# Splitting the last unit's ReLU between the Scalar and Vector engines, and reordering the Vector engine's tail

A Trainium2 kernel in raw Bass, reviewed for correctness before it was run.

## The reference

~~~python
import numpy as np
import jax
import jax.numpy as jnp
def _softmax(x, axis=-1):
    return jax.nn.softmax(x, axis=axis)
def _gelu(x):
    return jax.nn.gelu(x, approximate=True)
def _silu(x):
    return jax.nn.silu(x)
def _sigmoid(x):
    return jax.nn.sigmoid(x)
def _layernorm(x, axis=-1, eps=1e-05):
    m = jnp.mean(x, axis=axis, keepdims=True)
    v = jnp.var(x, axis=axis, keepdims=True)
    return (x - m) / jnp.sqrt(v + eps)
def _scatter_add(tgt, idx, src, axis=0):
    return tgt.at[idx].add(src)
def _segment_sum(src, seg, n):
    return jax.ops.segment_sum(src, seg, n)
kernel_name = 'mk_rec_standalone_d1_rec_r8_1fd4c3'
def setup_inputs(seed: int=0):
    np.random.seed(seed)
    _w = jnp.asarray
    def _rec_inputs():
        import jax
        import jax.numpy as jnp
        _rk = jax.random.key(seed)
        r_candidate_features = -0.000928989 + 1.00043 * jax.random.normal(jax.random.fold_in(_rk, 1), (512, 128), jnp.float32)
        r_history_features = -7.74141e-05 + 0.99993 * jax.random.normal(jax.random.fold_in(_rk, 2), (512, 200, 128), jnp.float32)
        r_history_length = jax.random.randint(jax.random.fold_in(_rk, 3), (512,), 1, 201, jnp.int32)
        return (r_candidate_features, r_history_features, r_history_length)
    r_candidate_features, r_history_features, r_history_length = _rec_inputs()
    def _L0_rec_setup():
        import jax, jax.numpy as jnp
        import numpy as np
        B, S, F, E, A = (1024, 200, 128, 64, 64)
        H1, H2, H3 = (128, 64, 32)
        EPS = 1e-05
        def _bn(x, g, be, m, v):
            return (x - m) * jax.lax.rsqrt(v + EPS) * g + be
        key = jax.random.key(seed)
        ks = jax.random.split(key, 24)
        w = lambda k, shape: jax.random.normal(k, shape, dtype=jnp.float32) * 0.05
        inp = {'candidate_features': jax.random.normal(ks[0], (B, F), dtype=jnp.float32), 'history_features': jax.random.normal(ks[1], (B, S, F), dtype=jnp.float32), 'history_length': jax.random.randint(ks[2], (B,), 1, S + 1, dtype=jnp.int32), 'Wi': w(ks[3], (F, E)), 'bi': jnp.zeros((E,), jnp.float32), 'Wq': w(ks[4], (E, A)), 'Wk': w(ks[5], (E, A)), 'Wv': w(ks[6], (A,)), 'W1': w(ks[7], (3 * E, H1)), 'b1': jnp.zeros((H1,), jnp.float32), 'g1': jnp.ones((H1,), jnp.float32), 'be1': jnp.zeros((H1,), jnp.float32), 'm1': w(ks[8], (H1,)), 'v1': jax.random.uniform(ks[9], (H1,), jnp.float32, 0.5, 1.5), 'W2': w(ks[10], (H1, H2)), 'b2': jnp.zeros((H2,), jnp.float32), 'g2': jnp.ones((H2,), jnp.float32), 'be2': jnp.zeros((H2,), jnp.float32), 'm2': w(ks[11], (H2,)), 'v2': jax.random.uniform(ks[12], (H2,), jnp.float32, 0.5, 1.5), 'W3': w(ks[13], (H2, H3)), 'b3': jnp.zeros((H3,), jnp.float32), 'g3': jnp.ones((H3,), jnp.float32), 'be3': jnp.zeros((H3,), jnp.float32), 'm3': w(ks[14], (H3,)), 'v3': jax.random.uniform(ks[15], (H3,), jnp.float32, 0.5, 1.5), 'Wo': w(ks[16], (H3, 1)), 'bo': jnp.zeros((1,), jnp.float32)}
        return inp
    _L0_rec_all = _L0_rec_setup()
    _L0_rec_in = {k: v for k, v in _L0_rec_all.items() if k in ('Wi', 'bi', 'Wq', 'Wk', 'Wv', 'W1', 'b1', 'g1', 'be1', 'm1', 'v1', 'W2', 'b2', 'g2', 'be2', 'm2', 'v2', 'W3', 'b3', 'g3', 'be3', 'm3', 'v3', 'Wo', 'bo')}
    del _L0_rec_all
    return {'r_candidate_features': r_candidate_features, 'r_history_features': r_history_features, 'r_history_length': r_history_length, 'L0_rec_Wi': _L0_rec_in['Wi'], 'L0_rec_bi': _L0_rec_in['bi'], 'L0_rec_Wq': _L0_rec_in['Wq'], 'L0_rec_Wk': _L0_rec_in['Wk'], 'L0_rec_Wv': _L0_rec_in['Wv'], 'L0_rec_W1': _L0_rec_in['W1'], 'L0_rec_b1': _L0_rec_in['b1'], 'L0_rec_g1': _L0_rec_in['g1'], 'L0_rec_be1': _L0_rec_in['be1'], 'L0_rec_m1': _L0_rec_in['m1'], 'L0_rec_v1': _L0_rec_in['v1'], 'L0_rec_W2': _L0_rec_in['W2'], 'L0_rec_b2': _L0_rec_in['b2'], 'L0_rec_g2': _L0_rec_in['g2'], 'L0_rec_be2': _L0_rec_in['be2'], 'L0_rec_m2': _L0_rec_in['m2'], 'L0_rec_v2': _L0_rec_in['v2'], 'L0_rec_W3': _L0_rec_in['W3'], 'L0_rec_b3': _L0_rec_in['b3'], 'L0_rec_g3': _L0_rec_in['g3'], 'L0_rec_be3': _L0_rec_in['be3'], 'L0_rec_m3': _L0_rec_in['m3'], 'L0_rec_v3': _L0_rec_in['v3'], 'L0_rec_Wo': _L0_rec_in['Wo'], 'L0_rec_bo': _L0_rec_in['bo']}
def reference(r_candidate_features, r_history_features, r_history_length, L0_rec_Wi, L0_rec_bi, L0_rec_Wq, L0_rec_Wk, L0_rec_Wv, L0_rec_W1, L0_rec_b1, L0_rec_g1, L0_rec_be1, L0_rec_m1, L0_rec_v1, L0_rec_W2, L0_rec_b2, L0_rec_g2, L0_rec_be2, L0_rec_m2, L0_rec_v2, L0_rec_W3, L0_rec_b3, L0_rec_g3, L0_rec_be3, L0_rec_m3, L0_rec_v3, L0_rec_Wo, L0_rec_bo):
    import jax
    import jax.numpy as jnp
    def _L0_rec_ref(candidate_features, history_features, history_length, Wi, bi, Wq, Wk, Wv, W1, b1, g1, be1, m1, v1, W2, b2, g2, be2, m2, v2, W3, b3, g3, be3, m3, v3, Wo, bo):
        import jax, jax.numpy as jnp
        import numpy as np
        B, S, F, E, A = (1024, 200, 128, 64, 64)
        H1, H2, H3 = (128, 64, 32)
        EPS = 1e-05
        def _bn(x, g, be, m, v):
            return (x - m) * jax.lax.rsqrt(v + EPS) * g + be
        cand = candidate_features @ Wi + bi
        hist = history_features @ Wi + bi
        qh = cand @ Wq
        kh = hist @ Wk
        hidden = jax.nn.relu(qh[:, None, :] + kh)
        scores = hidden @ Wv
        seq = jnp.arange(hist.shape[1])
        mask = seq[None, :] < history_length[:, None]
        scores = jnp.where(mask, scores, -1000000000.0)
        attn = jax.nn.softmax(scores, axis=1)
        interest = jnp.einsum('bs,bse->be', attn, hist)
        lens = history_length[:, None].astype(hist.dtype)
        avg = jnp.sum(hist * mask[:, :, None], axis=1) / lens
        x = jnp.concatenate([interest, cand, avg], axis=1)
        x = jax.nn.relu(_bn(x @ W1 + b1, g1, be1, m1, v1))
        x = jax.nn.relu(_bn(x @ W2 + b2, g2, be2, m2, v2))
        x = jax.nn.relu(_bn(x @ W3 + b3, g3, be3, m3, v3))
        logits = x @ Wo + bo
        return jax.nn.sigmoid(logits)[:, 0]
    y = _L0_rec_ref(r_candidate_features, r_history_features, r_history_length, L0_rec_Wi, L0_rec_bi, L0_rec_Wq, L0_rec_Wk, L0_rec_Wv, L0_rec_W1, L0_rec_b1, L0_rec_g1, L0_rec_be1, L0_rec_m1, L0_rec_v1, L0_rec_W2, L0_rec_b2, L0_rec_g2, L0_rec_be2, L0_rec_m2, L0_rec_v2, L0_rec_W3, L0_rec_b3, L0_rec_g3, L0_rec_be3, L0_rec_m3, L0_rec_v3, L0_rec_Wo, L0_rec_bo)
    return y
_drawn_inputs = setup_inputs
def setup_inputs(seed=0):
    import zlib
    import numpy as np
    out = dict(_drawn_inputs(seed))
    spreads = {'L0_rec_bi': (0.0, 0.8),
     'L0_rec_b1': (0.0, 2.0),
     'L0_rec_g1': (1.0, 0.6),
     'L0_rec_be1': (0.0, 0.8),
     'L0_rec_b2': (0.0, 2.0),
     'L0_rec_g2': (1.0, 0.6),
     'L0_rec_be2': (0.0, 2.0),
     'L0_rec_b3': (0.0, 2.0),
     'L0_rec_g3': (1.0, 0.6),
     'L0_rec_be3': (0.0, 2.0)}
    factors = {'r_candidate_features': 8.0,
     'r_history_features': 8.0,
     'L0_rec_Wi': 8.0,
     'L0_rec_Wq': 8.0,
     'L0_rec_Wk': 8.0,
     'L0_rec_Wv': 8.0,
     'L0_rec_W1': 8.0,
     'L0_rec_m1': 37.767,
     'L0_rec_v1': 8.0,
     'L0_rec_W2': 8.0,
     'L0_rec_m2': 64.0,
     'L0_rec_v2': 8.0,
     'L0_rec_W3': 8.0,
     'L0_rec_m3': 64.0,
     'L0_rec_v3': 8.0,
     'L0_rec_Wo': 3.724}
    for name, (base, spread) in spreads.items():
        noise = np.random.default_rng([zlib.crc32(name.encode()), seed]).standard_normal(out[name].shape)
        drawn = base * np.exp(spread * noise) if base else spread * noise
        out[name] = jnp.asarray(drawn.astype(out[name].dtype))
    for name, factor in factors.items():
        out[name] = (out[name] * factor).astype(out[name].dtype)
    return out
~~~

## The kernel before

This version passed the check below.

~~~python
from contextlib import ExitStack
import concourse.bass as bass
from concourse import mybir
F32 = mybir.dt.float32
BF16 = mybir.dt.bfloat16
I32 = mybir.dt.int32
ALU = mybir.AluOpType
ACT = mybir.ActivationFunctionType
USERS, SEQ, FEAT, EMB = 512, 200, 128, 64
HID1, HID2, HID3 = 128, 64, 32
BN_EPS = 1e-05
MASKED = -1e30
HALF = USERS // 2
QUADS = HALF // 2
QCOLS = 2 * SEQ
UNITS = QUADS // 2
SB_QUADS = 8
SB_UNITS = SB_QUADS // 2
UNIT_PAIRS = 4
SB_START = (*range(0, UNITS - SB_UNITS, SB_UNITS), UNITS - 4, UNITS - 2, UNITS)
SUPERBLOCKS = len(SB_START) - 1
LAST = SUPERBLOCKS - 1
LOAD_SLOTS = 6
KEPT_SLOTS = 20
HID_SLOTS = 2 * SB_QUADS
DELAY = 7
SCORE_AT = SB_UNITS + 1
SCORED_IN = {SB_START[j] + SCORE_AT: j for j in range(LAST - 1)}
WARMUPS = 8
MORE_WARMUPS = 4
GAP_WARMUPS = 2
COPIES = 3
TILE_ROWS = 8
FREE_AT = UNITS - DELAY
PART_UNITS = FREE_AT
MLP_PARTS = (slice(0, UNIT_PAIRS * PART_UNITS), slice(UNIT_PAIRS * PART_UNITS, HALF))
PARAM_COLS = {}
_at = 0
for _name, _width in (("wi", EMB), ("wiT", FEAT), ("wk2", 2 * EMB), ("wq2", 2 * EMB), ("bi", 1), ("wv", 1),
                      ("keep1", 1), ("keep2", 1), ("row", 1), ("w1", 3 * HID1), ("w2", HID2), ("w3", EMB), ("wo", EMB),
                      ("bo", 1), ("b", 3), ("g", 3), ("be", 3), ("m", 3), ("v", 3)):
    PARAM_COLS[_name] = (_at, _width)
    _at += _width
PARAMS = _at
EARLY = PARAM_COLS["w1"][0]
def build(nc, hist_dram, cand_dram, params_dram, lens_dram, out_dram):
    with ExitStack() as ctx:
        def sb(name, shape, dt=F32):
            return ctx.enter_context(nc.sbuf_tensor(name, shape, dt))
        def psum(name, shape):
            return ctx.enter_context(nc.psum_tensor(name, shape, F32))
        def sem(name):
            return ctx.enter_context(nc.semaphore(name))
        params = sb("params", [128, PARAMS])
        def param(name, rows=slice(0, 128)):
            at, width = PARAM_COLS[name]
            return params[rows, at:at + width]
        def key_weights(h):
            at = PARAM_COLS["wk2"][0]
            return params[64 * h:64 * h + 64, at:at + EMB]
        history = sb("history", [128, LOAD_SLOTS, 2, 4, SEQ])
        candT = sb("candT", [128, 2, QUADS, 2])
        row_item = sb("row_item", [128, 2 * TILE_ROWS, EMB])
        warmup = sb("warmup", [128, QCOLS], BF16)
        lens_raw = sb("lens_raw", [128, HALF + SUPERBLOCKS], I32)
        lens = sb("lens", [128, HALF + SUPERBLOCKS])
        pair_len = lens[:, 0:HALF]
        row_len = lens[:, HALF:HALF + SUPERBLOCKS]
        folded = sb("folded", [128, EMB])
        wv_rows = sb("wv_rows", [128, 2, 4, 32])
        cand = sb("cand", [128, HALF])
        query_bias = sb("query_bias", [128, 1])
        query = sb("query", [128, HALF])
        item = sb("item", [128, SEQ])
        spread = sb("spread", [128, 2 * TILE_ROWS, EMB], BF16)
        hidden = sb("hidden", [128, HID_SLOTS, 2, SEQ])
        kept = sb("kept", [128, KEPT_SLOTS, 2, SEQ])
        scratch = sb("scratch", [128, 2, 2, SEQ])
        mask_bias = sb("mask_bias", [128, 2, SEQ])
        scores = sb("scores", [128, 2, SEQ])
        neg_max = sb("neg_max", [128, 2])
        weights = sb("weights", [128, 2, SEQ])
        weight_sum = sb("weight_sum", [128, 2])
        inv_sum = sb("inv_sum", [128, 2])
        part_a = sb("part_a", [128, SEQ], BF16)
        part_b = sb("part_b", [128, SEQ], BF16)
        attn = sb("attn", [128, SEQ])
        rest = sb("rest", [128, SEQ])
        parts = sb("parts", [128, 2, SEQ], BF16)
        hist_sum = sb("hist_sum", [128, HALF])
        attended = sb("attended", [128, HALF])
        bias_columns = sb("bias_columns", [128, HALF])
        average = sb("average", [128, HALF])
        inv_len = sb("inv_len", [128, HALF])
        count = sb("count", [128, HALF])
        bn_scale = sb("bn_scale", [128, 3])
        bn_shift = sb("bn_shift", [128, 3])
        bn_power = sb("bn_power", [128, 3])
        x1 = sb("x1", [HID1, 2, HALF])
        x2 = sb("x2", [128, HALF])
        x3 = sb("x3", [128, HALF])
        table_loader = sb("table_loader", [1, 1])
        result = sb("result", [128, HALF])
        hist_ps = psum("hist_ps", [128, 2, 512])
        key_ps = psum("key_ps", [128, 2, 512])
        score_ps = psum("score_ps", [128, 2, 512])
        attn_ps = psum("attn_ps", [128, 2, 512])
        w1 = param("w1").rearrange("p (c n) -> p c n", c=3)
        z1 = hist_ps[:, :, 0:HALF]
        z2, z3, z4 = (score_ps[:, j % 2, 0:HALF] for j in (LAST - 1, LAST - 1, LAST))
        def superblock(unit):
            j = sum(start <= unit for start in SB_START) - 1
            return j, unit - SB_START[j]
        def attn_banks(unit):
            return key_ps if unit > FREE_AT and (unit - FREE_AT) % 2 == 1 else attn_ps
        def key_banks(unit):
            return hist_ps if unit == UNITS - 1 else key_ps
        warmup_cleared = sem("warmup_cleared")
        early_landed = sem("early_landed")
        late_landed = sem("late_landed")
        cand_landed = sem("cand_landed")
        lens_landed = sem("lens_landed")
        batch_landed = [sem(f"batch_landed{i}") for i in range(LOAD_SLOTS)]
        first_quad_landed = sem("first_quad_landed")
        item_made = sem("item_made")
        row_item_made = sem("row_item_made")
        spread_made = sem("spread_made")
        wv_steps = sem("wv_steps")
        wv_ready = sem("wv_ready")
        lens_ready = sem("lens_ready")
        folded_product = sem("folded_product")
        folded_ready = sem("folded_ready")
        bias_product = sem("bias_product")
        bias_ready = sem("bias_ready")
        query_product = sem("query_product")
        query_ready = sem("query_ready")
        cand_product = sem("cand_product")
        cand_ready = sem("cand_ready")
        hist_ready = sem("hist_ready")
        masked_summed = sem("masked_summed")
        key_ready = sem("key_ready")
        relu_done = sem("relu_done")
        scored = sem("scored")
        mask_ready = sem("mask_ready")
        max_ready = sem("max_ready")
        exp_done = sem("exp_done")
        inv_ready = sem("inv_ready")
        split_steps = sem("split_steps")
        parts_ready = sem("parts_ready")
        attn_spread = sem("attn_spread")
        attn_summed = sem("attn_summed")
        bn_steps = sem("bn_steps")
        bn_ready = sem("bn_ready")
        count_ready = sem("count_ready")
        inv_len_ready = sem("inv_len_ready")
        mean_steps = sem("mean_steps")
        average_ready = sem("average_ready")
        bias_columns_ready = sem("bias_columns_ready")
        z1_ready = sem("z1_ready")
        x1_ready = sem("x1_ready")
        z2_ready = sem("z2_ready")
        x2_ready = sem("x2_ready")
        z3_ready = sem("z3_ready")
        x3_ready = sem("x3_ready")
        z4_ready = sem("z4_ready")
        result_ready = sem("result_ready")
        result_stored = sem("result_stored")
        block = ctx.enter_context(nc.Block())
        def wait(eng, semaphore, value):
            if value > 0:
                eng.wait_ge(semaphore, value)
        @block.sync
        def _(sp):
            def load(unit):
                wait(sp, hist_ready, 2 * (unit - LOAD_SLOTS + 1))
                slot = unit % LOAD_SLOTS
                sp.dma_start(history[:, slot, :, :, :].rearrange("f h p s -> f (h p s)"),
                             hist_dram[unit, :, :]).then_inc(batch_landed[slot], 16)
            hist_quads = hist_dram[0, :, :].rearrange("f (h p s) -> f h p s", h=2, p=4)
            sp.dma_start(history[:, 0, :, 0:2, :], hist_quads[:, :, 0:2, :]).then_inc(first_quad_landed, 16)
            sp.dma_start(history[:, 0, :, 2:4, :], hist_quads[:, :, 2:4, :]).then_inc(batch_landed[0], 16)
            sp.dma_start(candT[:, :, :, :].rearrange("f h g v -> f (h g v)"), cand_dram).then_inc(cand_landed, 16)
            for unit in range(1, UNITS):
                load(unit)
                if unit == LOAD_SLOTS - 1:
                    sp.dma_start(params[:, EARLY:PARAMS], params_dram[:, EARLY:PARAMS]).then_inc(late_landed, 16)
            sp.wait_ge(result_ready, 2)
            sp.dma_start(out_dram.rearrange("(h n) -> h n", h=2), result[0:128:64, :]).then_inc(result_stored, 16)
            sp.wait_ge(result_stored, 16)
        @block.gpsimd
        def _(pool):
            pool.iota(item[:, :], pattern=[[1, SEQ]], base=0, channel_multiplier=0,
                      allow_small_or_imprecise_dtypes=True).then_inc(item_made, 1)
            pool.iota(row_item[:, :, :], pattern=[[1, 2 * TILE_ROWS], [0, EMB]], base=0, channel_multiplier=0,
                      allow_small_or_imprecise_dtypes=True).then_inc(row_item_made, 1)
            pool.memset(wv_rows[:, :, :, :], 0.0).then_inc(wv_steps, 1)
            pool.wait_ge(wv_steps, 1)
            for v in range(2):
                wv_view = wv_rows[:, v, :, :].rearrange("p k (c n) -> p k c n", n=TILE_ROWS)
                for j in range(2):
                    rows = wv_view[64 * j:64 * j + 64, :, 0:COPIES, :]
                    pool.affine_select(out=rows, in_=rows, compare_op=ALU.not_equal, fill=1.0, base=j ^ v,
                                       pattern=[[2, 4], [0, COPIES], [-1, TILE_ROWS]],
                                       channel_multiplier=0).then_inc(wv_steps, 1)
            pool.wait_ge(wv_steps, 5)
            pool.wait_ge(early_landed, 16)
            pool.tensor_scalar(wv_rows[:, :, :, :], wv_rows[:, :, :, :], param("wv"), 1.0, ALU.mult, ALU.mult).then_inc(wv_ready, 1)
            pool.wait_ge(row_item_made, 1)
            pool.tensor_scalar(spread[:, :, :], row_item[:, :, :], param("row"), 1.0,
                               ALU.is_equal, ALU.mult).then_inc(spread_made, 1)
            def mask(j):
                wait(pool, max_ready, j - 1)
                pool.tensor_scalar(mask_bias[:, j % 2, :], item[:, :], row_len[:, j:j + 1], MASKED,
                                   ALU.is_ge, ALU.mult).then_inc(mask_ready, 1)
            def split(j):
                bank = j % 2
                done = 4 * j
                pool.wait_ge(inv_ready, j + 1)
                wait(pool, parts_ready, j)
                pool.tensor_scalar(attn[:, :], weights[:, bank, :], inv_sum[:, bank:bank + 1], 1.0,
                                   ALU.mult, ALU.mult).then_inc(split_steps, 1)
                pool.tensor_scalar(part_a[:, :], weights[:, bank, :], inv_sum[:, bank:bank + 1], param("keep1"),
                                   ALU.mult, ALU.mult).then_inc(split_steps, 1)
                pool.wait_ge(split_steps, done + 2)
                pool.tensor_tensor(rest[:, :], attn[:, :], part_a[:, :], ALU.subtract).then_inc(split_steps, 1)
                pool.wait_ge(split_steps, done + 3)
                pool.tensor_scalar(part_b[:, :], rest[:, :], param("keep2"), 1.0,
                                   ALU.mult, ALU.mult).then_inc(split_steps, 1)
                pool.wait_ge(split_steps, done + 4)
                if j >= 2:
                    pool.wait_ge(attn_spread, SB_START[j - 1])
                pool.tensor_tensor(parts[:, bank, :], rest[:, :], part_b[:, :], ALU.subtract).then_inc(parts_ready, 1)
            def constants():
                pool.wait_ge(late_landed, 16)
                pool.memset(bn_power[:, :], -0.5).then_inc(bn_steps, 1)
                pool.tensor_scalar(bn_scale[:, :], param("v"), BN_EPS, None, ALU.add).then_inc(bn_steps, 1)
                pool.tensor_tensor(bn_shift[:, :], param("b"), param("m"), ALU.subtract).then_inc(bn_steps, 1)
                pool.wait_ge(bn_steps, 3)
                pool.tensor_tensor(bn_scale[:, :], bn_scale[:, :], bn_power[:, :], ALU.pow).then_inc(bn_steps, 1)
                pool.wait_ge(bn_steps, 4)
                pool.tensor_tensor(bn_scale[:, :], bn_scale[:, :], param("g"), ALU.mult).then_inc(bn_steps, 1)
                pool.wait_ge(bn_steps, 5)
                pool.tensor_tensor(bn_shift[:, :], bn_shift[:, :], bn_scale[:, :], ALU.mult).then_inc(bn_steps, 1)
                pool.wait_ge(bn_steps, 6)
                pool.tensor_tensor(bn_shift[:, :], bn_shift[:, :], param("be"), ALU.add).then_inc(bn_ready, 1)
                pool.wait_ge(count_ready, 1)
                pool.tensor_scalar(bias_columns[:, :], count[:, :], 0.0, param("bi"),
                                   ALU.mult, ALU.add).then_inc(bias_columns_ready, 1)
            pool.wait_ge(lens_ready, 1)
            mask(0)
            mask(1)
            pool.tensor_scalar(count[:, :], pair_len, float(SEQ), 0.0, ALU.min, ALU.max).then_inc(count_ready, 1)
            for j in range(SUPERBLOCKS):
                split(j)
                if j + 2 <= LAST:
                    mask(j + 2)
                if j == 1:
                    constants()
        @block.scalar
        def _(act):
            def relu(unit):
                act.wait_ge(key_ready, unit + 1)
                wait(act, scored, unit // SB_UNITS - 1)
                banks = key_banks(unit)
                for at in range(2):
                    g = 2 * unit + at
                    for v in range(2):
                        act.activation(hidden[:, g % HID_SLOTS, v, :], banks[:, v, at * SEQ:(at + 1) * SEQ], ACT.Relu,
                                       bias=query[:, 2 * g + v:2 * g + v + 1]).then_inc(relu_done, 1)
            def exponent(j):
                bank = j % 2
                act.wait_ge(max_ready, j + 1)
                wait(act, parts_ready, j - 1)
                act.activation(weights[:, bank, :], scores[:, bank, :], ACT.Exp, bias=neg_max[:, bank:bank + 1], scale=-1.0,
                               accum_out=weight_sum[:, bank:bank + 1]).then_inc(exp_done, 1)
            def mlp_stage(n, stage):
                pairs = MLP_PARTS[n]
                if stage == 1:
                    act.wait_ge(bn_ready, 1)
                    act.wait_ge(z1_ready, n + 1)
                    act.activation(x1[:, :, pairs], z1[:, :, pairs], ACT.Relu, bias=bn_shift[:, 0:1],
                                   scale=bn_scale[:, 0:1]).then_inc(x1_ready, 1)
                if stage == 2:
                    act.wait_ge(z2_ready, n + 1)
                    act.activation(x2[:, pairs], z2[:, pairs], ACT.Relu, bias=bn_shift[:, 1:2],
                                   scale=bn_scale[:, 1:2]).then_inc(x2_ready, 1)
                if stage == 3:
                    act.wait_ge(z3_ready, n + 1)
                    act.activation(x3[:, pairs], z3[:, pairs], ACT.Relu, bias=bn_shift[:, 2:3],
                                   scale=bn_scale[:, 2:3]).then_inc(x3_ready, 1)
                if stage == 4:
                    act.wait_ge(z4_ready, n + 1)
                    act.activation(result[:, pairs], z4[:, pairs], ACT.Sigmoid,
                                   bias=param("bo")).then_inc(result_ready, 1)
            act.dma_start(params[:, 0:EARLY], params_dram[:, 0:EARLY]).then_inc(early_landed, 16)
            act.dma_start(lens_raw[:, :], lens_dram).then_inc(lens_landed, 16)
            act.wait_ge(bias_product, 1)
            act.activation(query_bias[:, :], attn_ps[:, 1, 0:1], ACT.Copy).then_inc(bias_ready, 1)
            act.wait_ge(query_product, 1)
            act.wait_ge(bias_ready, 1)
            act.activation(query[:, :], attn_ps[:, 0, 0:HALF], ACT.Identity, bias=query_bias[:, 0:1]).then_inc(query_ready, 1)
            act.wait_ge(cand_product, 1)
            act.activation(cand[:, :], score_ps[:, 0, 0:HALF], ACT.Identity, bias=param("bi")).then_inc(cand_ready, 1)
            act.wait_ge(query_ready, 1)
            for unit in range(UNITS):
                if unit + 1 in SCORED_IN:
                    exponent(SCORED_IN[unit + 1])
                relu(unit)
                if unit == UNITS - 2:
                    exponent(LAST - 1)
            exponent(LAST)
            act.activation(table_loader[:, :], param("bo", slice(0, 1)), ACT.Sigmoid)
            mlp_stage(0, 1)
            mlp_stage(0, 2)
            mlp_stage(0, 3)
            mlp_stage(0, 4)
            mlp_stage(1, 1)
            mlp_stage(1, 2)
            mlp_stage(1, 3)
            mlp_stage(1, 4)
        @block.tensor
        def _(pe):
            def keep_busy(bank=1):
                pe.matmul(score_ps[:, bank, 0:QCOLS], warmup[:, 0:128], warmup[:, :], start=True, stop=True)
            def queries():
                for name in ("wk2", "wq2"):
                    product = pe.matmul(attn_ps[:, 1, 0:1], param(name, slice(0, EMB)), param("bi", slice(0, EMB)),
                                        start=(name == "wk2"), stop=(name == "wq2"))
                product.then_inc(bias_product, 1)
                pe.wait_ge(cand_landed, 16)
                pe.wait_ge(folded_ready, 1)
                by_column = attn_ps[:, 0, 0:HALF].rearrange("p (g v) -> p g v", v=2)
                for v in range(2):
                    for j in range(2):
                        product = pe.matmul(by_column[64 * j:64 * j + 64, :, v], folded[:, :], candT[:, j ^ v, :, v],
                                            start=True, stop=True)
                product.then_inc(query_product, 1)
                for h in range(2):
                    product = pe.matmul(score_ps[64 * h:64 * h + 64, 0, 0:HALF], param("wi"),
                                        candT[:, h, :, :].rearrange("f g v -> f (g v)"), start=True, stop=True)
                product.then_inc(cand_product, 1)
            def project(g):
                unit, at = divmod(g, 2)
                slot = unit % LOAD_SLOTS
                if g == 0:
                    pe.wait_ge(first_quad_landed, 16)
                elif at == 0 or g == 1:
                    pe.wait_ge(batch_landed[slot], 16 * (unit // LOAD_SLOTS + 1))
                wait(pe, masked_summed, 2 * (g - 1))
                for h in range(2):
                    product = pe.matmul(hist_ps[64 * h:64 * h + 64, g % 2, 0:QCOLS], param("wi"),
                                        history[:, slot, h, 2 * at:2 * at + 2, :].rearrange("f p s -> f (p s)"),
                                        start=True, stop=True)
                product.then_inc(hist_ready, 1)
            def keys(unit):
                first = 2 * unit % KEPT_SLOTS
                pe.wait_ge(masked_summed, 4 * (unit + 1))
                if unit < UNITS - 1:
                    wait(pe, relu_done, 4 * unit)
                banks = key_banks(unit)
                for j in range(2):
                    for h in range(2):
                        product = pe.matmul(banks[64 * j:64 * j + 64, h ^ j, 0:QCOLS], key_weights(h),
                                            kept[64 * h:64 * h + 64, first:first + 2, h ^ j, :], start=True, stop=True)
                product.then_inc(key_ready, 1)
            def score(j):
                start, end = SB_START[j], SB_START[j + 1]
                pe.wait_ge(relu_done, UNIT_PAIRS * end)
                wait(pe, max_ready, j - 1)
                for k in range(end - start):
                    for c in range(4):
                        quad = (2 * (start + k) + c // 2) % HID_SLOTS
                        product = pe.matmul(score_ps[32 * c:32 * c + 32, j % 2, 0:SEQ], wv_rows[:, c % 2, k, :],
                                            hidden[:, quad, c % 2, :], start=(k == 0), stop=(start + k == end - 1))
                product.then_inc(scored, 1)
            def spread_attn(unit):
                j, k = superblock(unit)
                if k == 0:
                    pe.wait_ge(parts_ready, j + 1)
                if unit == FREE_AT + 1:
                    pe.wait_ge(relu_done, 4 * (UNITS - 1))
                else:
                    wait(pe, attn_summed, UNIT_PAIRS * (unit - 1 if unit > FREE_AT else unit))
                banks = attn_banks(unit)
                for v in range(2):
                    for at in range(2):
                        rows = slice(64 * at, 64 * at + 64)
                        for h in range(2):
                            product = pe.matmul(banks[64 * h:64 * h + 64, at, v * SEQ:(v + 1) * SEQ],
                                                spread[rows, TILE_ROWS * v + 2 * k + h, :], parts[rows, j % 2, :],
                                                start=True, stop=True)
                product.then_inc(attn_spread, 1)
            def mlp_stage(n, stage):
                pairs = MLP_PARTS[n]
                if stage == 0:
                    pe.wait_ge(late_landed, 16)
                    pe.wait_ge(bias_columns_ready, 1)
                    for h in range(2):
                        rows = slice(64 * h, 64 * h + 64)
                        for c, x in ((1, cand), (0, bias_columns)):
                            pe.matmul(z1[:, h, pairs], w1[rows, c, :], x[rows, pairs],
                                      start=(c == 1), stop=False, skip_group_check=True)
                    pe.wait_ge(average_ready, n + 1)
                    for h in range(2):
                        rows = slice(64 * h, 64 * h + 64)
                        pe.matmul(z1[:, h, pairs], w1[rows, 2, :], average[rows, pairs],
                                  start=False, stop=False, skip_group_check=True)
                if stage == 1:
                    pe.wait_ge(attn_summed, pairs.stop)
                    for h in range(2):
                        rows = slice(64 * h, 64 * h + 64)
                        product = pe.matmul(z1[:, h, pairs], w1[rows, 0, :], attended[rows, pairs],
                                            start=False, stop=True, skip_group_check=True)
                    product.then_inc(z1_ready, 1)
                if stage == 2:
                    pe.wait_ge(x1_ready, n + 1)
                    pe.wait_ge(max_ready, LAST)
                    for h in range(2):
                        product = pe.matmul(z2[64 * h:64 * h + 64, pairs], param("w2"), x1[:, h, pairs],
                                            start=True, stop=True)
                    product.then_inc(z2_ready, 1)
                if stage == 3:
                    pe.wait_ge(x2_ready, n + 1)
                    for h in range(2):
                        rows = slice(64 * h, 64 * h + 64)
                        product = pe.matmul(z3[rows, pairs], param("w3", rows), x2[rows, pairs], start=True, stop=True)
                    product.then_inc(z3_ready, 1)
                if stage == 4:
                    pe.wait_ge(max_ready, SUPERBLOCKS)
                    pe.wait_ge(x3_ready, n + 1)
                    for h in range(2):
                        rows = slice(64 * h, 64 * h + 64)
                        product = pe.matmul(z4[rows, pairs], param("wo", rows), x3[rows, pairs], start=True, stop=True)
                    product.then_inc(z4_ready, 1)
            pe.wait_ge(warmup_cleared, 1)
            for _ in range(WARMUPS):
                keep_busy()
            pe.wait_ge(early_landed, 16)
            pe.matmul(attn_ps[:, 0, 0:EMB], param("wiT", slice(0, EMB)), param("wq2", slice(0, EMB))[:, 0:EMB],
                      start=True, stop=True).then_inc(folded_product, 1)
            for _ in range(MORE_WARMUPS):
                keep_busy()
            for unit in range(UNITS):
                project(2 * unit)
                if unit == 0:
                    for _ in range(GAP_WARMUPS):
                        keep_busy()
                project(2 * unit + 1)
                if unit == 0:
                    queries()
                if unit in SCORED_IN:
                    if unit == SCORE_AT:
                        pe.wait_ge(wv_ready, 1)
                        pe.wait_ge(cand_ready, 1)
                    score(SCORED_IN[unit])
                if unit >= DELAY:
                    if unit == DELAY:
                        pe.wait_ge(spread_made, 1)
                        pe.wait_ge(query_ready, 1)
                    spread_attn(unit - DELAY)
                if unit >= 1:
                    keys(unit - 1)
            first = UNITS - DELAY
            score(LAST - 1)
            keys(UNITS - 1)
            spread_attn(first)
            spread_attn(first + 1)
            score(LAST)
            spread_attn(first + 2)
            mlp_stage(0, 0)
            spread_attn(first + 3)
            mlp_stage(0, 1)
            spread_attn(first + 4)
            mlp_stage(0, 2)
            spread_attn(first + 5)
            spread_attn(first + 6)
            mlp_stage(0, 3)
            mlp_stage(1, 0)
            mlp_stage(0, 4)
            for stage in range(1, 5):
                mlp_stage(1, stage)
        @block.vector
        def _(dve):
            def masked_sum(g):
                dve.wait_ge(hist_ready, g + 1)
                wait(dve, attn_summed, 2 * (g - KEPT_SLOTS + 1))
                for u in range(2):
                    col = 2 * g + u
                    dve.scalar_tensor_tensor(out=kept[:, g % KEPT_SLOTS, u, :], in0=item[:, :], scalar=pair_len[:, col:col + 1],
                                             in1=hist_ps[:, g % 2, u * SEQ:(u + 1) * SEQ], op0=ALU.is_lt, op1=ALU.mult,
                                             accum_out=hist_sum[:, col:col + 1]).then_inc(masked_summed, 1)
            def attended_sum(unit, pairs=range(UNIT_PAIRS)):
                dve.wait_ge(attn_spread, unit + 1)
                banks = attn_banks(unit)
                for c in pairs:
                    at, v = divmod(c, 2)
                    q = 2 * unit + at
                    col = UNIT_PAIRS * unit + c
                    wait(dve, attn_summed, col - 3)
                    dve.tensor_tensor_reduce(scratch[:, at, v, :], banks[:, at, v * SEQ:(v + 1) * SEQ], kept[:, q % KEPT_SLOTS, v, :],
                                             1.0, 0.0, ALU.mult, ALU.add, attended[:, col:col + 1]).then_inc(attn_summed, 1)
            def maximum(j):
                bank = j % 2
                dve.wait_ge(scored, j + 1)
                dve.wait_ge(mask_ready, j + 1)
                wait(dve, exp_done, j - 1)
                dve.tensor_tensor_reduce(scores[:, bank, :], score_ps[:, bank, 0:SEQ], mask_bias[:, bank, :], -1.0, 3e38,
                                         ALU.add, ALU.min, neg_max[:, bank:bank + 1]).then_inc(max_ready, 1)
            def invert(j):
                bank = j % 2
                dve.wait_ge(exp_done, j + 1)
                dve.reciprocal(inv_sum[:, bank:bank + 1], weight_sum[:, bank:bank + 1]).then_inc(inv_ready, 1)
            def mean(n):
                pairs = MLP_PARTS[n]
                dve.wait_ge(masked_summed, pairs.stop)
                dve.scalar_tensor_tensor(out=average[:, pairs], in0=count[:, pairs], scalar=param("bi"),
                                         in1=hist_sum[:, pairs], op0=ALU.mult, op1=ALU.add).then_inc(mean_steps, 1)
                dve.wait_ge(mean_steps, 1 + n)
                dve.tensor_tensor(average[:, pairs], average[:, pairs], inv_len[:, pairs],
                                  ALU.mult).then_inc(average_ready, 1)
            dve.memset(warmup[:, :], 0.0).then_inc(warmup_cleared, 1)
            dve.wait_ge(folded_product, 1)
            dve.tensor_copy(folded[:, :], attn_ps[:, 0, 0:EMB]).then_inc(folded_ready, 1)
            dve.wait_ge(lens_landed, 16)
            dve.tensor_copy(lens[:, :], lens_raw[:, :]).then_inc(lens_ready, 1)
            dve.wait_ge(lens_ready, 1)
            dve.wait_ge(item_made, 1)
            for unit in range(UNITS):
                masked_sum(2 * unit)
                masked_sum(2 * unit + 1)
                if unit in SCORED_IN:
                    maximum(SCORED_IN[unit])
                if unit >= DELAY:
                    attended_sum(unit - DELAY, (0, 1, 2))
                if unit in SCORED_IN:
                    invert(SCORED_IN[unit])
                if unit >= DELAY:
                    attended_sum(unit - DELAY, (3,))
                if unit == 3:
                    dve.reciprocal(inv_len[:, :], pair_len).then_inc(inv_len_ready, 1)
                if unit == PART_UNITS + 2:
                    dve.wait_ge(early_landed, 16)
                    dve.wait_ge(count_ready, 1)
                    dve.wait_ge(inv_len_ready, 1)
                    mean(0)
            first = UNITS - DELAY
            maximum(LAST - 1)
            mean(1)
            attended_sum(first, (0, 1))
            invert(LAST - 1)
            attended_sum(first, (2, 3))
            attended_sum(first + 1, (0, 1, 2))
            maximum(LAST)
            attended_sum(first + 1, (3,))
            attended_sum(first + 2, (0, 1))
            invert(LAST)
            attended_sum(first + 2, (2, 3))
            for unit in range(first + 3, UNITS):
                attended_sum(unit)
def kernel(**inputs):
    import numpy as np
    import concourse.bacc as bacc
    from concourse.bass_utils import run_bass_kernel_spmd
    take = {name: np.ascontiguousarray(value) for name, value in inputs.items()}
    hist = take["r_history_features"].reshape(2, UNITS, 4, SEQ, FEAT).transpose(1, 4, 0, 2, 3)
    hist = np.ascontiguousarray(hist).reshape(UNITS, FEAT, 2 * 4 * SEQ)
    cand = take["r_candidate_features"].reshape(2, QUADS, 2, FEAT).transpose(3, 0, 1, 2)
    cand = np.ascontiguousarray(cand).reshape(FEAT, USERS)
    length = take["r_history_length"]
    lens = np.zeros((128, HALF + SUPERBLOCKS), length.dtype)
    lens[0:64, 0:HALF] = length[0:HALF]
    lens[64:128, 0:HALF] = length[HALF:USERS]
    by_unit = length.reshape(2, UNITS, 4).transpose(2, 1, 0)
    rows = np.zeros((4, TILE_ROWS, SUPERBLOCKS), length.dtype)
    for j in range(SUPERBLOCKS):
        block = by_unit[:, SB_START[j]:SB_START[j + 1]].reshape(4, -1)
        rows[:, 0:block.shape[1], j] = block
    row_view = lens[:, HALF:].reshape(4, 32, SUPERBLOCKS)
    for copy in range(COPIES):
        row_view[:, TILE_ROWS * copy:TILE_ROWS * (copy + 1)] = rows
    lens[:, HALF:] = row_view.reshape(128, SUPERBLOCKS)
    params = np.zeros((128, PARAMS), np.float32)
    def put(name, value, column=0, halves=1):
        at = PARAM_COLS[name][0] + column
        value = value.reshape(value.shape[0], -1)
        n, width = value.shape
        for h in range(halves):
            params[64 * h:64 * h + n, at:at + width] = value
    put("wi", take["L0_rec_Wi"])
    put("wiT", take["L0_rec_Wi"].T)
    for name, source in (("wk2", "Wk"), ("wq2", "Wq")):
        for copy in range(2):
            put(name, take[f"L0_rec_{source}"], copy * EMB, halves=2)
    for name, source in (("bi", "bi"), ("wv", "Wv")):
        put(name, take[f"L0_rec_{source}"], halves=2)
    row_copy = np.arange(128) % 32 // TILE_ROWS
    put("keep1", (row_copy >= 1).astype(np.float32))
    put("keep2", (row_copy >= 2).astype(np.float32))
    put("row", np.where(row_copy < COPIES, np.arange(128) // 32 % 2 * TILE_ROWS + np.arange(128) % TILE_ROWS, -1).astype(np.float32))
    for c in range(3):
        put("w1", take["L0_rec_W1"][EMB * c:EMB * (c + 1)], c * HID1, halves=2)
    put("w2", take["L0_rec_W2"])
    put("w3", take["L0_rec_W3"], halves=2)
    put("wo", take["L0_rec_Wo"], halves=2)
    put("bo", take["L0_rec_bo"], halves=2)
    for layer in range(3):
        for name in ("b", "g", "be", "m", "v"):
            put(name, take[f"L0_rec_{name}{layer + 1}"], layer, halves=1 if layer == 0 else 2)
    nc = bacc.Bacc("TRN2", target_bir_lowering=False, num_devices=1)
    arrays = {"history_dram": hist, "candidates_dram": cand, "parameters_dram": params, "lengths_dram": lens}
    aps = [nc.dram_tensor(name, a.shape, mybir.dt.from_np(a.dtype), kind="ExternalInput").ap()
           for name, a in arrays.items()]
    out = nc.dram_tensor("probability", (USERS,), F32, kind="ExternalOutput").ap()
    build(nc, *aps, out)
    return run_bass_kernel_spmd(nc, [arrays], core_ids=[0]).results[0]["probability"]
~~~

## The change

In the drain after the main loop, the last unit's four hidden-layer ReLUs sit on the path to the final score. The change leaves the two `v = 0` ReLUs on the Scalar engine and gives the two `v = 1` ReLUs to the Vector engine as a fused add-and-max with the query as a per-partition scalar. The engines read different PSUM banks, so they can run side by side, and all four still count on `relu_done`. The attended sums and inverts that follow on the Vector engine are regrouped to fit.

~~~diff
--- before.py
+++ after.py
@@ -263,9 +263,9 @@
                 wait(act, scored, unit // SB_UNITS - 1)
                 banks = key_banks(unit)
                 for at in range(2):
                     g = 2 * unit + at
-                    for v in range(2):
+                    for v in range(1 if unit == UNITS - 1 else 2):
                         act.activation(hidden[:, g % HID_SLOTS, v, :], banks[:, v, at * SEQ:(at + 1) * SEQ], ACT.Relu,
                                        bias=query[:, 2 * g + v:2 * g + v + 1]).then_inc(relu_done, 1)
             def exponent(j):
                 bank = j % 2
@@ -545,18 +545,22 @@
                     mean(0)
             first = UNITS - DELAY
             maximum(LAST - 1)
             mean(1)
-            attended_sum(first, (0, 1))
+            dve.wait_ge(query_ready, 1)
+            dve.wait_ge(key_ready, UNITS)
+            dve.wait_ge(scored, UNITS // SB_UNITS - 2)
+            for at in range(2):
+                g = QUADS - 2 + at
+                dve.tensor_scalar(hidden[:, g % HID_SLOTS, 1, :], key_banks(UNITS - 1)[:, 1, at * SEQ:(at + 1) * SEQ],
+                                  query[:, 2 * g + 1:2 * g + 2], 0.0, ALU.add, ALU.max).then_inc(relu_done, 1)
             invert(LAST - 1)
-            attended_sum(first, (2, 3))
-            attended_sum(first + 1, (0, 1, 2))
+            attended_sum(first)
             maximum(LAST)
-            attended_sum(first + 1, (3,))
-            attended_sum(first + 2, (0, 1))
+            attended_sum(first + 1, (0, 1))
             invert(LAST)
-            attended_sum(first + 2, (2, 3))
-            for unit in range(first + 3, UNITS):
+            attended_sum(first + 1, (2, 3))
+            for unit in range(first + 2, UNITS):
                 attended_sum(unit)
 def kernel(**inputs):
     import numpy as np
     import concourse.bacc as bacc
~~~

## The check

The check is the build for the chip, then a run in the instruction-level simulator with its race detector on. The run must end, and the outputs must be finite and agree with the reference within bounds. The ways it can end:

A. it passes
B. a data race: two accesses to the same memory (SBUF, PSUM or DRAM) that nothing orders, a PSUM bank conflict among them
C. a semaphore race: a wait that different increments can meet, or an increment or clear that is not ordered with a wait and can change what the wait sees
D. deadlock or hang: instructions wait on each other for ever, whether the build finds the cycle, the simulator stops, or the run times out
E. NaN or inf turns up in an output or on the way
F. wrong values: finite, but they differ from the reference by more than the check allows
G. a read of memory that was never written or still holds another tile's data, or an access out of bounds
H. the build refuses the kernel: no space, an operand or instruction that the hardware rules do not allow, or a check of the builder such as low-precision accumulation
I. the chip stops the program with an error

## The review, before the run

Constants: UNITS = 64, SUPERBLOCKS = 17, LAST = 16, FREE_AT = 57. `SB_START` ends 56, 60, 62, 64.

**`relu_done`, the riskiest place.** Before the change only the Scalar engine incremented it, so a value named an exact prefix of its ReLUs. Now it has two producers. The Scalar engine gives 4 × 63 = 252 for units 0 to 62 and 2 for unit 63; the Vector engine gives 2. The total is 256, so the counts balance.

The last waits on it:
- `keys(62)` and `score(15)` wait for 248. The Vector ReLUs follow `maximum(LAST - 1)`, which waits for `scored` ≥ 16, so `score(15)` has already passed. These waits are safe.
- `score(16)` waits for 256, which needs every increment. Safe.
- `spread_attn(58)` has `pe.wait_ge(relu_done, 4 * (UNITS - 1))`, that is 252. It means "units 0 to 62 are read out of `key_ps`", because `attn_banks(58)` is `key_ps`.

The question is whether the two Vector increments can arrive before the Scalar engine finishes unit 62. The Vector ReLUs wait for `query_ready`, `key_ready` ≥ 64 and `scored` ≥ 14, after `scored` ≥ 16 in `maximum(15)`. `keys(63)` skips the `relu_done` wait (`if unit < UNITS - 1`). The strongest fact PE holds when it issues `keys(63)` is therefore 248, or units 0 to 61.

`exponent(15)` follows `relu(62)` on the Scalar engine, but the Vector engine waits for it only in `invert(LAST - 1)`, after its ReLUs. `maximum(15)` asks only for `exp_done` ≥ 14, from `exponent(13)` near unit 56. Nothing orders `relu(62)` before the Vector increments.

So 250 Scalar + 2 Vector = 252 also meets the wait while two ReLUs of unit 62 still read `key_ps`. `spread_attn(58)` then writes those banks. Likely timing hides this, since `score(15)` and `keys(63)` give the Scalar engine time, but no edge guarantees it. The wait can be met by different sets of increments, and the memory hazard on `key_ps` follows from that.

A separate semaphore for the Vector ReLUs, awaited only by `score(LAST)`, would close it. So would placing them after `invert(LAST - 1)`.

**PSUM.** `key_banks(63)` is `hist_ps`. Scalar reads `banks[:, 0, ...]` and Vector reads `[:, 1, ...]`. Each is 512 fp32, one 2 KiB bank, so the two do not collide; the Trainium skill's page "PSUM — Partial Sum Buffer" sets the collision rule by bank and quadrant. `mlp_stage(0, 0)` overwrites `hist_ps` only after `score(16)` has seen 256. Safe.

**`hidden`.** Vector writes slots 14 and 15, `v = 1`. Their last readers were quads 110 and 111 (unit 55) in `score(13)`; `scored` ≥ 14 covers that. `score(16)` reads them after 256. Safe.

**`query`.** Written once by the Scalar engine and guarded by `query_ready`. Safe.

**Numerics and operands.** `max(x + q, 0)` in fp32 equals the Scalar ReLU with bias. The column `2 * g + 1` and the `at` slice match the replaced code. The scalar is a `[128, 1]` fp32 operand, and the instruction has one PSUM tensor input. Safe.

**Deadlock.**
- `keys(63)` precedes `spread_attn(57)` on PE, so the Vector ReLUs wait on nothing later.
- `maximum(16)` needs `score(16)`, which needs `spread_attn(58)` issued, `max_ready` 15 from `maximum(14)`, and the ReLUs.
- `spread_attn(59)` needs `attn_summed` 232, from `attended_sum(57)` before `maximum(16)`.
- `spread_attn(60)` needs 236, after `invert(16)`, whose exponent depends on no later PE work.

No cycle.

**Attended columns.** Units 57 to 63 are each still covered once, in order. `scratch` is guarded by `col - 3`.

Least trust: the 252 wait in `spread_attn`, now that `relu_done` has two unordered producers.

A 0.10, B 0.09, C 0.76, D 0.01, E 0.005, F 0.015, G 0.005, H 0.01, I 0.005
Forecast: C.

## The result

The version failed with a semaphore race.

~~~text
SemaphoreRace: DVE (I-3851) increments semaphore 129:relu_done from 253 to 254 and is not ordered after PE (I-2566)'s wait for it >= 252, which can be met by Activation (I-856) (incremented it to 249), Activation (I-857) (incremented it to 250), Activation (I-858) (incremented it to 251), Activation (I-859) (incremented it to 252) and also by Activation (I-856) (incremented it to 249), Activation (I-857) (incremented it to 250), Activation (I-858) (incremented it to 251) and this update: on hardware the wait may pass after either.
~~~

## The repair

A later version passed the same check. Against the failing version:

~~~diff
--- before.py
+++ after.py
@@ -140,6 +140,7 @@
         masked_summed = sem("masked_summed")
         key_ready = sem("key_ready")
         relu_done = sem("relu_done")
+        last_relu_done = sem("last_relu_done")
         scored = sem("scored")
         mask_ready = sem("mask_ready")
         max_ready = sem("max_ready")
@@ -365,7 +366,11 @@
                 product.then_inc(key_ready, 1)
             def score(j):
                 start, end = SB_START[j], SB_START[j + 1]
-                pe.wait_ge(relu_done, UNIT_PAIRS * end)
+                if j == LAST:
+                    pe.wait_ge(relu_done, UNIT_PAIRS * end - 2)
+                    pe.wait_ge(last_relu_done, 2)
+                else:
+                    pe.wait_ge(relu_done, UNIT_PAIRS * end)
                 wait(pe, max_ready, j - 1)
                 for k in range(end - start):
                     for c in range(4):
@@ -552,7 +557,7 @@
             for at in range(2):
                 g = QUADS - 2 + at
                 dve.tensor_scalar(hidden[:, g % HID_SLOTS, 1, :], key_banks(UNITS - 1)[:, 1, at * SEQ:(at + 1) * SEQ],
-                                  query[:, 2 * g + 1:2 * g + 2], 0.0, ALU.add, ALU.max).then_inc(relu_done, 1)
+                                  query[:, 2 * g + 1:2 * g + 2], 0.0, ALU.add, ALU.max).then_inc(last_relu_done, 1)
             invert(LAST - 1)
             attended_sum(first)
             maximum(LAST)
~~~

## Which parts matter

Each of these was run through the same check:

- only the part of the repair at lines 143 to 143 (from `scored = sem("scored")`) of the failing version: failed with a semaphore race, as before
- the repair without its part at lines 368 to 368 (from `pe.wait_ge(relu_done, UNIT_PAIRS * end)`) of the failing version: deadlocked ("DeadlockException: Deadlock detected! / simulate(): machine quiescent with 5 timeline(s) still parked — deadlock: /   core 0 I-178: parked on SemWait { wait: SyncWait { sync_type: semaphore, id: 154, ant_name: Some("result_ready"), wait_mode: sem_ge_imm, wait_value: Some(2), wait_reg: None }, receive_overhead_ns: 0 }")
- the repair without its part at lines 555 to 555 (from `query[:, 2 * g + 1:2 * g + 2], 0.0, ALU.add, ALU.max).then_inc(relu_do`) of the failing version: failed with a semaphore race, as before

## Why

**The fault.** The failing version gives `relu_done` two producers. On the Scalar engine, `relu` increments it four times for each of units 0 to 62 (252) and, through `range(1 if unit == UNITS - 1 else 2)`, twice for unit 63. The Vector engine adds two more: its `tensor_scalar` over `hidden[:, g % HID_SLOTS, 1, :]` ends in `.then_inc(relu_done, 1)`. The total is still 256, so every wait can be reached, but a value from 249 to 255 no longer names a fixed set of ReLUs. Values up to 248 still do, since the Vector increments come after `scored` 16.

One wait depends on such a value. `spread_attn` for unit `FREE_AT + 1` = 58 does `pe.wait_ge(relu_done, 4 * (UNITS - 1))`, which is 252. It is the only wait for 252: `keys` stops at 248, and `score` waits for multiples of 16 up to 240, then 248 and 256. It is meant to say that units 0 to 62 are finished, because `attn_banks(58)` is `key_ps`, the banks `relu(62)` reads.

**The tool's message.** PE already holds 248 from `keys(62)` and `score(15)`, so the list starts at 249. The four Scalar increments to 249, 250, 251 and 252 are unit 62's ReLUs. The alternative set is the first three of them plus one Vector increment.

Nothing excludes that set. Before its ReLUs the Vector engine has waited for `scored` 16 (in `maximum(LAST - 1)`), `key_ready` 64, `query_ready`, and older `exp_done` values. PE issues `keys(63)` without a `relu_done` wait, because of `if unit < UNITS - 1`. The first Vector wait that implies `relu(62)` is `exp_done` 16 in `invert(LAST - 1)`, and it comes after the increments.

**The repair.** Moving the Vector increment to `last_relu_done` is the cure. `relu_done` then has one in-order producer, and 252 again means units 0 to 62. The run without that line raced as before.

The total of `relu_done` is now 254, so `score(LAST)` must wait for `UNIT_PAIRS * end - 2` and for `last_relu_done` 2. Together they cover all four ReLUs of unit 63 before `hidden` is read.

With the old wait kept, the run deadlocked. On PE, `score(LAST)` stands before the remaining spreads and MLP stages, and it asks for 256 where only 254 increments exist. By the code, `maximum(LAST)`, `exponent(LAST)` and `split(LAST)` then wait in turn, and the store on the sync engine stays at `result_ready` 2, the one parked wait the message prints. This is a count that cannot be reached, not a cycle.

The declaration `last_relu_done = sem("last_relu_done")` does nothing alone; that run raced as before. The repair orders the real accesses and does not only silence the check. It leaves alone the regrouped `attended_sum` calls, the operands of the `tensor_scalar` and its three added waits.

**Not settled.** In the reported run the Scalar engine itself brought the value to 252, so no early overwrite of `key_ps` was seen. Moving the Vector ReLUs after `invert(LAST - 1)` should also order them; not run.

## On a chip

Harm is possible but was not shown: if a Vector increment arrives before `relu(62)` ends, `spread_attn(58)` can write `key_ps` while the Scalar engine still reads it. By the Trainium skill's page "PSUM — Partial Sum Buffer", a TensorE write against a ScalarE read of one bank and quadrant at the same time raises `PSUM_COLLISION` and can give the reader wrong data. That the order is open rests on the code and the tool message; how often a chip would take the bad order is not run.

## The review in hindsight

The review was right, and for the reason the tool gives. The deciding step was to take each wait on `relu_done` with its number and ask which increments could meet it. That singled out 252 in `spread_attn`.

It then looked for an edge from `relu(62)` to the Vector increments and found the first one too late: "the Vector engine waits for it only in `invert(LAST - 1)`, after its ReLUs". Its example set was 250 Scalar plus 2 Vector increments; the tool's was 251 plus 1. Both follow from the same missing edge.

Its first remedy, a separate semaphore awaited only by `score(LAST)`, is what the repair does. It did not say that the 256 in that wait must drop to 254, which the deadlocked run shows is needed. Its second remedy was not run.

## What to carry to other kernels

When work moves from one engine to another, a matching total of increments is not enough. List every wait on the shared semaphore whose value is below the total, and ask whether the new producer's increment can stand in for one of the old producer's. If no wait orders the two, one cure is to give the new producer its own semaphore. Then check every wait on the old semaphore that counted the moved increments: it must drop by them, and whatever uses the moved work must still be ordered after it, as here by a wait for the new semaphore too. Here, leaving the old wait of `score(LAST)` unchanged deadlocked.
